# A change to a kernel

A Trainium2 kernel in Tile. Each change is traced through the code before it is run; then its result is given, and at the end why.

## The inputs

From the reference program:

~~~python
kernel_name = 'mk_gnn_resnorm_d4_gnn_r16_d47cf1'
~~~

The reference program's inputs, by name, type and shape:

~~~text
x: float32 [6250, 64]
src: int32 [106250]
dst: int32 [106250]
edge_type_16: int32 [106250]
edge_type_8: int32 [106250]
L0_gnn_weight: float32 [16, 64, 64]
L1_gnn_beta: float32 [1]
L2_gnn_W_l: float32 [64, 384]
L2_gnn_W_r: float32 [64, 384]
L2_gnn_att: float32 [6, 64]
L2_gnn_bias: float32 [64]
L3_gnn_W: float32 [2, 64, 64]
L3_gnn_coeff: float32 [8, 2]
L3_gnn_h_bias: float32 [64]
L3_gnn_loop_weight: float32 [64, 64]
~~~

## The kernel

This version passes the check below. Parts that the changes do not touch are left out, as marked.

~~~python
# ... lines 1 to 3 stand in the diff
import concourse.tile as tile
from concourse import mybir
from concourse.masks import make_identity
F32 = mybir.dt.float32
F16 = mybir.dt.float16
BF16 = mybir.dt.bfloat16
I32 = mybir.dt.int32
AF = mybir.ActivationFunctionType
OP = mybir.AluOpType
AX = mybir.AxisListType
PSUM = bass.MemoryType.PSUM
DRAM = bass.MemoryType.DRAM
N = 6250
E = 106250
D = 64
W = 125
NG = N // W
TJ = 18
EG = TJ * 128
RG = 7
RW = RG * TJ
NR = (NG + RG - 1) // RG
NT = NG * TJ
BS = 170
NB = E // BS
PAD = EG + 128
R0 = 16
R3 = 8
H = 6
BIG = 1e30
EPS = 1e-5
C1 = 130
SELU_S = 1.0507009873554804934193349852946
SELU_A = 1.6732632423543772848170429916717
LO = [0, 4, 10, 18, 24, 31, 38, 44, 51, 59, 66, 72, 80, 87, 94, 101, 108, 115]
HI = [11, 19, 28, 36, 44, 52, 61, 69, 76, 85, 92, 101, 109, 117, 124, 124, 124, 124]
WW = [(20, 24, 28, 32, 18)[j // 4] for j in range(TJ)]
WJ = [min(max((LO[j] + HI[j] + 1 - WW[j]) // 2, 0), W - WW[j]) for j in range(TJ)]
NQ = (TJ + 3) // 4
RUNS = [(0, 4, 0, 2), (4, 4, 22, 7), (8, 4, 49, 7), (12, 3, 79, 7), (15, 3, 93, 0)]
RJ = [w + d * t for _, n, w, d in RUNS for t in range(n)]
assert all(r <= w and w + n <= r + 32 and r + 32 <= W for r, w, n in zip(RJ, WJ, WW))
NBT = (NG + 3) // 4
NO = 6
TS = NBT + NO
# ... lines 49 to 54 stand in the diff
    p = np.arange(128)
    j = p % TJ
    c = np.zeros((128, 32), np.float32)
    c[:, 0] = 128 * j
    c[:, 1] = np.array(WJ)[j]
    c[:, 2] = (np.array(WJ) + np.array(WW))[j] - 1
    c[:, 5] = p
    for r in range(NR):
        c[:, 8 + r] = W * (RG * r + p // TJ)
    c[:NG, 16] = W * np.arange(NG)
    c[:, 3] = np.array(RJ)[j]
    c[64:, 4] = p[64:] % 32
    sel = np.zeros((W, TJ, 2, 64), np.float16)
    for t in range(TJ):
        for m in range(32):
            sel[RJ[t] + m, t, 0, m] = 1
            sel[RJ[t] + m, t, 1, 32 + m] = 1
    return {"c_col": c, "c_sel": sel}
def stage(inputs, small=False):
    f = {k: np.ascontiguousarray(np.asarray(v)) for k, v in inputs.items()}
    pad = np.zeros((PAD, 4), f["src"].dtype)
    pad[:, 1] = 1 << 20
    ed = np.stack([f["src"], f["dst"], f["edge_type_16"], f["edge_type_8"]], axis=1)
    a = {
        "x": f["x"],
        "edges": np.concatenate([ed, pad], axis=0),
        "dst": np.concatenate([f["dst"], pad[:512, 1]]),
# ... lines 82 to 103 left out
def bcast(ap, p):
    return bass.AP(tensor=ap.tensor, offset=ap.offset, ap=[[0, p]] + list(ap.ap))
def alloc(k):
    nc, i, cp = k.nc, k.i, k.cp
# ... lines 108 to 115 left out
    k.zero = cp.tile([1, 512], F16, name="zero")
    nc.vector.memset(k.zero, 0.0)
    k.sti = cp.tile([128, NR], I32, name="sti")
    k.idx = cp.tile([128, NT], I32, name="idx")
    k.rell = cp.tile([128, NG, 4 * NQ], F16, name="rell")
    nc.vector.memset(k.rell, -1.0)
# ... lines 122 to 129 left out
    k.slrow = k.dp.tile([NG, NBT * 128], F16, name="slrow")
    k.srrow = k.dp.tile([NG, SG], F16, name="srrow")
    k.relrow = k.dp.tile([NT, 128], F16, name="relrow")
    k.strow = k.dp.tile([NT, 128], BF16, name="strow")
# ... lines 134 to 141 left out
    k.tab1 = k.dp.tile([N, C1], F16, name="tab1")
    k.tab2 = k.dp.tile([N, 128], F16, name="tab2")
    k.tab3 = k.dp.tile([N, 128], F32, name="tab3")
def prologue(k):
    tc, nc, i = k.tc, k.nc, k.i
    c0 = k.c0
# ... lines 148 to 184 left out
    ad = k.dp.tile([NG], F32, name="ad")
# ... lines 186 to 198 left out
    st = c0.tile([128, NR], F32, name="st")
    nc.vector.tensor_scalar(st, a7, k.ccol[:, 0:1], float(E), op0=OP.add, op1=OP.min)
    nc.vector.tensor_scalar(st, st, 4.0, None, op0=OP.mult)
    nc.vector.tensor_copy(k.sti, st)
    k.key0 = c0.tile([128, NT], F32, name="key0")
def prep(k, r):
    nc, i, pp = k.nc, k.i, k.pp
    n = min(RW, NT - r * RW)
    t0 = r * RW
# ... lines 208 to 239 left out
    nc.sync.dma_start(k.relrow[t0:t0 + n], rw[:n])
    nc.sync.dma_start(k.strow[t0:t0 + n], sb[:n])
# ... lines 242 to 244 left out
    nc.vector.tensor_copy(k.idx[:, t0:t0 + n], pt[:, 0, :n])
    nc.vector.tensor_copy(k.rel[:, t0:t0 + n], pt[:, 1, :n])
    nc.vector.tensor_copy(k.key0[:, t0:t0 + n], pt[:, 2, :n])
    nc.vector.tensor_scalar(k.rell[:, r * RG:r * RG + n // TJ, :TJ],
# ... lines 249 to 257 left out
    nc.vector.tensor_scalar(v[:, 2, :n], k.rel[:, t0:t0 + n], 1.0, None, op0=OP.add)
    src, sg, tb = pt[:, 0, :n], f[:, 0, :n], f[:, 1, :n]
    nc.vector.tensor_scalar(sg, src, -(W - 1) / 2.0, 1.0 / W, op0=OP.add, op1=OP.mult)
    nc.vector.tensor_scalar(sg, sg, RND, -RND, op0=OP.add, op1=OP.add)
    nc.vector.tensor_copy(v[:, 0, :n], sg)
    nc.vector.scalar_tensor_tensor(v[:, 1, :n], sg, -float(W), src, op0=OP.mult, op1=OP.add)
# ... lines 264 to 267 left out
    nc.vector.tensor_scalar(c[:, 2, :n], k.rel[:, t0:t0 + n], 0.0, None, op0=OP.is_ge)
    nc.vector.scalar_tensor_tensor(c[:, 3, :n], sg, 1.0, c[:, 2, :n], op0=OP.add, op1=OP.mult)
def bucket(k, g):
    nc, wp = k.nc, k.bp
    r, t0 = divmod(g * TJ, RW)
    v = k.vals[r][:, :, t0:t0 + TJ]
    c = k.ecol[r][:, :, t0:t0 + TJ]
    ob = wp.tile([128, TJ, NG], F16, name="ob")
    nc.vector.tensor_tensor(ob, k.io[:, None, 1:NG + 1].to_broadcast([128, TJ, NG]),
                            c[:, 3, :, None].to_broadcast([128, TJ, NG]), op=OP.is_equal)
    C = [k.pc.tile([128, TJ // 2, NG], F32, name=f"C{h}", tag=f"c{h}") for h in range(2)]
    hj = TJ // 2
    for h in range(2):
        nc.tensor.matmul(C[h], k.tri, ob[:, h * hj:(h + 1) * hj], start=True, stop=False,
                         skip_group_check=True)
    for j in range(TJ - 1):
        for h in range(2):
            j0 = max(j + 1, h * hj)
            m = (h + 1) * hj - j0
            if m > 0:
                nc.tensor.matmul(C[h][:, j0 - h * hj:hj], k.one,
                                 ob[:, j:j + 1].to_broadcast([128, m, NG]), start=False,
                                 stop=False, skip_group_check=True)
# ... lines 291 to 317 left out
    nc.vector.scalar_tensor_tensor(to, to, float(NBT), c[:, 1], op0=OP.add, op1=OP.subtract)
# ... lines 319 to 324 left out
    nc.vector.tensor_tensor(ot, k.io[:, None, 1:TS + 1].to_broadcast([128, TJ, TS]),
                            ti[:, :, None].to_broadcast([128, TJ, TS]), op=OP.is_equal)
    yield
    ov4 = wp.tile([128, TJ, 4, TS], F16, name="ov4")
    for a in range(4):
        nc.vector.tensor_tensor(ov4[:, :, a], ot, v[:, a, :, None].to_broadcast([128, TJ, TS]),
# ... lines 331 to 333 left out
    for j in range(TJ):
        nc.scalar.activation(op[:, j], k.io[:, :128], AF.Abs, bias=pi[:, j:j + 1])
        if j % 6 == 5:
            nc.scalar.activation(op[:, j - 5:j + 1], op[:, j - 5:j + 1], AF.Relu, bias=1.0,
                                 scale=-1.0)
# ... lines 339 to 347 left out
    nc.vector.scalar_tensor_tensor(k.idx2[:, g], pl[:, 0, NBT:], float(W), pv[:, 0, NBT:],
# ... lines 349 to 355 left out
    nc.sync.dma_start(k.slrow[g].rearrange("(t p) -> t p", p=128), rw[:NBT])
    nc.sync.dma_start(k.srrow[g].rearrange("(t p) -> t p", p=128), rw[TS:])
    yield
def onehots(k, wp, rel, name, bufs=2):
    o = wp.tile([128, 5, W, 4], F16, name=name, bufs=bufs)
    k.nc.vector.tensor_tensor(
        o, k.io4[:, None].to_broadcast([128, 5, W, 4]),
        rel.rearrange("p (q t) -> p q t", t=4)[:, :, None, :].to_broadcast([128, 5, W, 4]),
        op=OP.is_equal)
    return o
def gather(k, g, table, cols, dt, tag):
    G = k.gp.tile([128, TJ, cols], dt, name=tag)
# ... lines 368 to 373 left out
def rsqrt(k, wp, out, v, eps):
# ... lines 375 to 378 left out
    nc.scalar.activation(c[:, 1:2], c[:, 1:2], AF.Exp, scale=-0.5)
# ... lines 380 to 391 left out
def layer0(k, g):
    nc, wp = k.nc, k.wp
    G0 = gather(k, g, k.i["x"], D, F32, "g0")
    for _ in range(10):
# ... lines 396 to 399 left out
    A = [k.pA.tile([128, 512], F32, name=f"A{b}", tag="a") for b in range(4)]
    for b in range(4):
        nc.tensor.matmul(A[b], k.zero[:, :128], k.zero, start=True, stop=False,
                         skip_group_check=True)
    for j in range(TJ):
# ... lines 405 to 409 left out
        b, o = divmod(w, 512)
        n0 = min(n, 512 - o)
        nc.tensor.matmul(A[b][:, o:o + n0], G[:, j].rearrange("p a d -> p (a d)"), oh[:, :n0],
                         start=False, stop=False, skip_group_check=True)
        if n0 < n:
            nc.tensor.matmul(A[b + 1][:, :n - n0], G[:, j].rearrange("p a d -> p (a d)"),
                             oh[:, n0:n], start=False, stop=False, skip_group_check=True)
# ... lines 417 to 419 left out
    for b in range(4):
        src = A[b].rearrange("p (d r) -> p r d", r=R0)
        nc.scalar.copy(S[:, :, 32 * b:32 * b + 32], src)
# ... lines 423 to 436 left out
    c = wp.tile([W, 4], F32, name="c1")
# ... lines 438 to 442 left out
    t = k.T1[:, g]
# ... lines 444 to 449 left out
def slot_loads(k, g, rows):
    nc, lp = k.nc, k.lp
    sl = lp.tile([W, NBT * 128], F16, name="sl")
# ... lines 453 to 463 left out
def layer1(k, g):
    nc, wp = k.nc, k.wp
    G = k.gp.tile([128, TS, C1], F16, name="g1")
    overflow(k, g, G[:, NBT:], k.tab1[:, :])
    sl, sr = slot_loads(k, g, True)
    for _ in range(3):
        yield
    os_ = wp.tile([W, NBT * 128], F16, name="os1")
    nc.vector.tensor_scalar(os_, sl, k.ccol[:W, 5:6], None, op0=OP.is_equal)
    x = k.xs[:, g, None, :].to_broadcast([W, 2, D])
# ... lines 474 to 486 left out
    for c0 in range(0, NBT, 3):
        c1 = min(NBT, c0 + 3)
        gp = k.pg.tile([128, 3, C1], F32, name="gps", tag="g")
        for t in range(c0, c1):
            for i in range(4):
                b = 4 * t + i
                o = gp[32 * i:32 * i + 32, t - c0]
                if b < NG:
                    nc.tensor.matmul(o, os_[:, 32 * b:32 * b + 32], k.T1[:, b], start=True,
                                     stop=True, skip_group_check=True)
                else:
                    nc.tensor.matmul(o, k.zero[:, :32], k.zero[:, :C1], start=True, stop=True,
                                     skip_group_check=True)
        nc.scalar.copy(G[:, c0:c1], gp[:, :c1 - c0])
        yield
    GT = wp.tile([128, TS, 128], F16, name="GT")
    for c0 in range(0, TS, 8):
        c1 = min(TS, c0 + 8)
        gp = k.pt.tile([128, 8, 128], F16, name="gpT", tag="t")
        for j in range(c0, c1):
            nc.tensor.transpose(gp[:, j - c0], G[:, j, 0:128], k.idh)
        if c0 == 8:
            nc.vector.tensor_copy(GT[:, c0:c1], gp[:, :c1 - c0])
        else:
            nc.scalar.copy(GT[:, c0:c1], gp[:, :c1 - c0])
# ... lines 512 to 537 left out
    nc.vector.tensor_mul(X, X, nr[:, :, None].to_broadcast([128, TS, D]))
    yield
    ag = k.pa.tile([W, D], F32, name="ag", tag="a")
    for c0 in range(0, TS, 4):
        c1 = min(TS, c0 + 4)
        pT = k.pT.tile([128, 4, 128], F32, name="pT", tag="p")
        for j in range(c0, c1):
            nc.tensor.transpose(pT[:, j - c0, :W], Pm[:, 128 * j:128 * j + 128], k.idf[:W, :W])
        ph = wp.tile([128, 4, W], F32, name="ph", bufs=3)
        nc.scalar.copy(ph[:, :c1 - c0], pT[:, :c1 - c0, :W])
        yield
        for j in range(c0, c1):
# ... lines 550 to 558 left out
    t = wp.tile([W, 128], F16, name="t2")
    nc.scalar.copy(t[:, 0:D], k.xs[:, g])
    nc.vector.tensor_sub(t[:, D:2 * D], k.xs[:, g], t[:, 0:D])
    nc.sync.dma_start(k.tab2[g * W:(g + 1) * W], t)
    yield
def setup2(k):
    nc, i, cp = k.nc, k.i, k.cp
    sel = k.pp.tile([W, TJ, 2, 64], F16, name="selh", bufs=1)
    nc.scalar.dma_start(sel, i["c_sel"])
    k.sel = cp.tile([W, TJ, 2, 64], BF16, name="sel")
    nc.vector.tensor_copy(k.sel, sel)
    wf = k.pp.tile([128, 3, H * D], F32, name="wf", bufs=1)
    nc.scalar.dma_start(wf[:, 0], i["wl"])
    nc.scalar.dma_start(wf[:, 1], i["wr"])
    ab = k.pp.tile([128, H * D], F32, name="ab", bufs=1)
    nc.scalar.dma_start(ab, bcast(i["att"], 128))
    nc.vector.tensor_add(wf[:, 2], wf[:, 0], wf[:, 1])
    k.WH = cp.tile([128, 3, 2, 440], F16, name="WH")
    nc.vector.memset(k.WH, 0.0)
    pr = k.pp.tile([128, H * D], F32, name="pr", bufs=1)
    v = k.pp.tile([128, 3, H], F32, name="v2s", bufs=1)
    for s in range(3):
        nc.scalar.copy(k.WH[:, s, 0, :H * D], wf[:, s])
        nc.vector.tensor_sub(k.WH[:, s, 1, :H * D], wf[:, s], k.WH[:, s, 0, :H * D])
        nc.vector.scalar_tensor_tensor(pr, wf[:, s], 0.2, ab, op0=OP.mult, op1=OP.mult)
        nc.vector.tensor_reduce(v[:, s], pr.rearrange("p (h f) -> p h f", h=H), axis=AX.X,
# ... lines 585 to 592 stand in the diff
    nc.vector.tensor_scalar(k.attc, k.attc, 0.8, None, op0=OP.mult)
    w3 = k.pp.tile([128, 3, D], F32, name="w3f", bufs=1)
    nc.scalar.dma_start(w3[:, 0:2], i["w3"])
    nc.scalar.dma_start(w3[:, 2], i["lw"])
    k.W3 = cp.tile([128, 2, 3 * D], F16, name="W3")
    w3 = w3.rearrange("p a d -> p (a d)")
    nc.vector.tensor_copy(k.W3[:, 0], w3)
    nc.vector.tensor_sub(k.W3[:, 1], w3, k.W3[:, 0])
    k.hb = cp.tile([W, D], F32, name="hb")
    nc.scalar.dma_start(k.hb, bcast(i["hb"], W))
    k.cof = cp.tile([128, 2 * R3], F32, name="cof")
    nc.scalar.dma_start(k.cof, bcast(i["coeff"], 128))
    k.b2 = cp.tile([W, D], F32, name="b2")
    nc.scalar.dma_start(k.b2, bcast(i["bias2"], W))
# ... lines 607 to 618 stand in the diff
class Blk:
    def __init__(self, k, s_, g, q):
        self.k, self.s_, self.g, self.q = k, s_, g, q
        self.js = list(range(4 * q, min(4 * q + 4, TJ)))
        self.n = 128 * len(self.js)
    def s1(self):
        k, s_, q, n, js = self.k, self.s_, self.q, self.n, self.js
        nc, wp, G = k.nc, k.wp, s_.G
        tp = k.pt.tile([128, 512], F16, name="tp", tag="t")
        for t, j in enumerate(js):
            nc.tensor.transpose(tp[:, 128 * t:128 * t + 128], G[:, j], k.idh)
        self.XT = XT = wp.tile([128, 512], F16, name="XT", bufs=3)
        nc.scalar.copy(XT[:, :n], tp[:, :n])
        nc.scalar.copy(s_.XO[:D, 512 * q:512 * q + n], tp[:D, :n])
        self.rs = []
    def s2(self, c):
        k, s_, n = self.k, self.s_, self.n
        nc, wp = k.nc, k.wp
        z = k.pz.tile([128, 512], F32, name="z", tag="z")
        nc.tensor.matmul(z[:, :n], k.WH[:, 0, 0, 128 * c:128 * c + 128], self.XT[:, :n],
                         start=True, stop=False, skip_group_check=True)
        for t, j in enumerate(self.js):
            nc.tensor.matmul(z[:, 128 * t:128 * t + 128], s_.GRW[:, j, 128 * c:128 * c + 128],
                             s_.XO[:, 128 * j:128 * j + 128], start=False,
                             stop=j == self.js[-1], skip_group_check=True)
        r = wp.tile([128, 512], F32, name="rs", bufs=6)
        nc.scalar.activation(r[:, :n], z[:, :n], AF.Relu)
        self.rs.append(r)
    def s3(self):
        k, s_ = self.k, self.s_
        for c in range(-2, 3):
            for t, j in enumerate(self.js):
                rows, o = quad(j)
                if c == -2:
                    lhs, rhs = k.WH[:, 0, 0, 384 + o:416 + o], self.XT[:, 128 * t:128 * t + 128]
                elif c == -1:
                    lhs, rhs = s_.GRW[:, j, 384 + o:416 + o], s_.XO[:, 128 * j:128 * j + 128]
                else:
# ... lines 657 to 673 stand in the diff
                          bass.AP(tensor=k.strow.tensor,
                                  offset=k.strow.offset + (g * TJ + q) * 128,
                                  ap=[[512, ns], [0, H], [1, 128]]))
    xp = k.pt.tile([128, 128], F16, name="xp", tag="t")
# ... lines 678 to 684 stand in the diff
    gw = wp.tile([W, 2, 440], F16, name="gw")
# ... lines 686 to 691 stand in the diff
        for s in range(2):
            nc.sync.dma_start(s_.GRW[D + 32 * s:D + 32 * s + 32, j:j + n],
                              bass.AP(tensor=grt.tensor, offset=grt.offset + w * 880 + s * 440,
# ... lines 695 to 701 stand in the diff
        for s in range(2):
# ... lines 703 to 709 stand in the diff
                         skip_group_check=True)
    for s in range(2):
        nc.tensor.matmul(es[96:128], k.WH[:, 2, s, 408:440], xw, start=s == 0, stop=s == 1,
# ... lines 713 to 733 stand in the diff
        spv = bass.AP(tensor=sp.tensor, offset=sp.offset + 6 * o,
                      ap=[list(sp.ap[0]), [6, s], [32, q], [1, H]])
        nc.vector.tensor_copy(MCv[:, o:o + s, :q, 0:H], spv)
        nc.vector.tensor_sub(MCv[:, o:o + s, :q, H:2 * H], spv, MCv[:, o:o + s, :q, 0:H])
    yield
# ... lines 739 to 749 stand in the diff
    nc.vector.tensor_add(m2, MS[:, :, 0:H], MS[:, :, H:2 * H])
    pb = wp.tile([W, 2], F32, name="pb")
    nc.vector.tensor_scalar(pb, MS[:, :, 12], -1.0, BIG, op0=OP.add, op1=OP.mult)
    nc.vector.tensor_add(m2, m2, pb[:, :, None].to_broadcast([W, 2, H]))
    m1 = wp.tile([W, H], F32, name="m1")
    nc.vector.tensor_max(m1, m2[:, 0], m2[:, 1])
    nc.vector.tensor_max(m1, m1, en[:, 0])
    nm = wp.tile([W, 2, H], BF16, name="nm")
    nc.vector.tensor_scalar(nm[:, 0], m1, -1.0, None, op0=OP.mult)
    nc.vector.scalar_tensor_tensor(nm[:, 1], m1, -1.0, nm[:, 0], op0=OP.mult, op1=OP.subtract)
    yield
    np_ = k.pt.tile([128, TJ, H], F32, name="np", tag="t")
    for j in range(TJ):
# ... lines 763 to 769 stand in the diff
    yield
    for j in range(TJ):
# ... lines 772 to 782 stand in the diff
        ppv = bass.AP(tensor=pp_.tensor, offset=pp_.offset + 6 * o,
                      ap=[list(pp_.ap[0]), [6, s], [32, q], [1, H]])
        nc.vector.tensor_scalar(pf[:, 4 * o:4 * o + s * q].rearrange("p (s q) h -> p s q h", q=q),
                                ppv, 3e4, None, op0=OP.min)
    ph = wp.tile([128, TJ, 12], F16, name="ph2")
    nc.vector.tensor_copy(ph[:, :, 0:H], pf[:, :TJ])
    nc.vector.tensor_sub(ph[:, :, H:12], pf[:, :TJ], ph[:, :, 0:H])
    yield
    ag = [k.pa.tile([128, 512], F32, name=f"ag{s}", tag="a") for s in range(2)]
    den = ag[1][:12, 256:384]
    for t in (ag[0], ag[1]):
        nc.tensor.matmul(t[:, :510], k.zero[:, :128], k.zero[:, :510], start=True, stop=False,
                         skip_group_check=True)
    for q in range(NQ):
        js = list(range(4 * q, min(4 * q + 4, TJ)))
        nt = len(js)
        n = WW[js[0]]
        oh = wp.tile([128, 4, 32, H], F16, name="oh6")
        for t, j in enumerate(js):
# ... lines 802 to 810 stand in the diff
                             stop=False, skip_group_check=True)
            for s in range(2):
                d0 = min(max(85 - w, 0), n)
                if d0:
                    nc.tensor.matmul(ag[0][:, 6 * w:6 * (w + d0)], G[:, j], po[s][:, t, :d0],
                                     start=False, stop=False, skip_group_check=True)
                if d0 < n:
                    nc.tensor.matmul(ag[1][:, 6 * (w + d0 - 85):6 * (w + n - 85)], G[:, j],
                                     po[s][:, t, d0:n], start=False, stop=False,
                                     skip_group_check=True)
        yield
    A = wp.tile([128, 2, H, W], F16, name="A2")
    for s, (d0, d1) in enumerate(((0, 85), (85, W))):
        src = ag[s][:, :6 * (d1 - d0)].rearrange("p (d h) -> p h d", h=H)
        nc.scalar.copy(A[:, 0, :, d0:d1], src)
        nc.vector.tensor_sub(A[:, 1, :, d0:d1], src, A[:, 0, :, d0:d1])
    ds_ = wp.tile([12, 128], F32, name="ds")
    nc.vector.tensor_copy(ds_, den)
# ... lines 829 to 834 stand in the diff
    nc.vector.scalar_tensor_tensor(dn[:, 0:H], dn[:, 0:H], 1e-16, dn[:, H:12], op0=OP.add,
                                   op1=OP.add)
# ... lines 837 to 843 stand in the diff
                         stop=s == 1)
    o = k.pt.tile([W, H, D], F32, name="o2", tag="t")
    for h in range(H):
        for n_, (s, s2) in enumerate(((0, 0), (0, 1), (1, 0), (1, 1))):
            nc.tensor.matmul(o[:, h], A[:, s, h], k.WH[:, 0, s2, D * h:D * h + D], start=n_ == 0,
                             stop=n_ == 3)
    yield
# ... lines 851 to 856 stand in the diff
    nc.vector.tensor_scalar(v[:, 1], v[:, 0], 0.0, None, op0=OP.min)
    nc.scalar.activation(v[:, 1], v[:, 1], AF.Exp)
# ... lines 859 to 864 stand in the diff
    yield
    x = k.xs[:, g]
    xh = wp.tile([W, 2, D], F16, name="xh3")
    nc.scalar.copy(xh[:, 0], x)
# ... lines 869 to 880 stand in the diff
    nc.vector.tensor_copy(k.Y[:, g, 0], y32)
# ... lines 882 to 923 stand in the diff
    with k.tc.tile_pool(name="cf", bufs=2) as p:
        for b in range(2):
            c = k.c2[:, b].rearrange("p g t -> p (g t)")
            for v in range(R3):
                co = k.cof[:, 2 * v + b:2 * v + b + 1]
                t = p.tile([128, NG * TS], F32, name="cft") if v else c
                nc.vector.tensor_scalar(t, et, float(v), co, op0=OP.is_equal, op1=OP.mult)
                if v:
                    nc.vector.tensor_add(c, c, t)
def layer3(k, g):
    nc, wp = k.nc, k.wp
    Go = k.gp.tile([128, NO, 128], F32, name="go")
    overflow(k, g, Go, k.tab3[:, :])
    sl = slot_loads(k, g, False)
    for _ in range(2):
        yield
    os_ = wp.tile([W, NBT * 128], F16, name="os1")
    nc.vector.tensor_scalar(os_, sl, k.ccol[:W, 5:6], None, op0=OP.is_equal)
    od = onehots(k, wp, k.rel2[:, g], "od")
    ms = wp.tile([128, TS, D], F32, name="ms")
    mh = wp.tile([128, TS, 2, D], F16, name="mh")
    A = k.pa.tile([W, 128], F32, name="A3", tag="a")
    yield
    for c0 in range(0, TS, 4):
        c1 = min(TS, c0 + 4)
        if c0 < NBT:
            gp = k.pg.tile([128, 4, 128], F32, name="g3p", tag="g")
        for t in range(c0, min(c1, NBT)):
            for i in range(4):
                b = 4 * t + i
                o = gp[32 * i:32 * i + 32, t - c0]
                if b < NG:
                    for h in range(2):
                        nc.tensor.matmul(o, os_[:, 32 * b:32 * b + 32], k.Y[:, b, h],
                                         start=h == 0, stop=h == 1, skip_group_check=True)
# ... lines 959 to 970 stand in the diff
        for t in range(c0, c1):
            nc.tensor.matmul(A, od[:, t // 4, :, t % 4], mh[:, t].rearrange("p a d -> p (a d)"), start=t == 0,
                             stop=t == TS - 1)
        yield
    y = wp.tile([W, D], F32, name="y")
    nc.vector.tensor_add(y, k.xs[:, g], A[:, 0:D])
    nc.vector.tensor_add(y, y, A[:, D:2 * D])
    yield
# ... lines 979 to 994 stand in the diff
    ne = (e + 127) // 128
    with ExitStack() as ctx:
        cp = ctx.enter_context(tc.tile_pool(name="gcp", bufs=1))
        wp = ctx.enter_context(tc.tile_pool(name="gwp", bufs=1))
        ps = ctx.enter_context(tc.tile_pool(name="gps", bufs=1, space=PSUM))
        dp = ctx.enter_context(tc.tile_pool(name="gdp", bufs=1, space=DRAM))
        tabs = [dp.tile([nd * 128, D + 2], F32, name=f"gtab{a}") for a in range(2)]
        io = cp.tile([128, 128], F32, name="gio")
        nc.gpsimd.iota(io, pattern=[[1, 128]], base=0, channel_multiplier=0,
                       allow_small_or_imprecise_dtypes=True)
        idf = cp.tile([128, 128], F32, name="gidf")
        make_identity(nc, idf)
        w0 = cp.tile([D, R0, D], F32, name="gw0")
        nc.sync.dma_start(w0.rearrange("p r o -> p (r o)"), i["w0"][0:D])
        wl = cp.tile([D, 2, H * D], F32, name="gwl")
        nc.sync.dma_start(wl[:, 0], i["wl"][0:D])
        nc.sync.dma_start(wl[:, 1], i["wr"][0:D])
        att = cp.tile([128, H * D], F32, name="gatt")
        nc.sync.dma_start(att, bcast(i["att"], 128))
        b2 = cp.tile([128, D], F32, name="gb2")
        nc.sync.dma_start(b2, bcast(i["bias2"], 128))
        w3 = cp.tile([D, 2, D], F32, name="gw3")
        nc.sync.dma_start(w3, i["w3"][0:D])
        cof = cp.tile([128, 2 * R3], F32, name="gcof")
        nc.sync.dma_start(cof, bcast(i["coeff"], 128))
        hb = cp.tile([128, D], F32, name="ghb")
# ... lines 1021 to 1096 left out
        def max_tile(heads, oh, at):
            ng = wp.tile([128, 128], F32, name="gng")
            nc.vector.tensor_scalar(ng, oh, -1.0, BIG, op0=OP.add, op1=OP.mult)
            for h in range(heads):
                m = wp.tile([128, 128], F32, name="gm")
                nc.vector.scalar_tensor_tensor(m, oh, at[:, h:h + 1], ng, op0=OP.mult, op1=OP.add)
# ... lines 1103 to 1137 left out
        def sum0(tab, dv):
            nc.vector.memset(acc, 0.0)
            with tc.For_i(0, ne * 128, 128) as ev:
                ef, xs, oh, _ = edge(tab, ev, False)
# ... lines 1142 to 1150 left out
        def sum3(tab, dv):
            nc.vector.memset(acc, 0.0)
            with tc.For_i(0, ne * 128, 128) as ev:
                ef, xs, oh, _ = edge(tab, ev, False)
# ... lines 1155 to 1183 left out
        def update2(x, y):
# ... lines 1185 to 1196 left out
            nc.vector.scalar_tensor_tensor(v[:, 0], v[:, 0], 1.0 / H, b2, op0=OP.mult, op1=OP.add)
# ... lines 1198 to 1213 left out
        for L in range(4):
            src, dst = tabs[L % 2], tabs[1 - L % 2]
            nc.vector.memset(base, 0.0)
            with tc.For_i(0, nd * 128, 128) as dv:
                (sum0, sum1, sum2, sum3)[L](src, dv)
                xr = wp.tile([128, D + 2], F32, name="gxr")
                nc.sync.dma_start(xr, src[bass.ds(dv, 128)])
# ... lines 1221 to 1231 left out
def flag(k):
    nc = k.nc
    with k.tc.tile_pool(name="fl", bufs=1) as p, \
            k.tc.tile_pool(name="flps", bufs=1, space=PSUM) as ps:
# ... lines 1236 to 1247 left out
        nc.vector.tensor_reduce(c[:, 2:3], k.cnt, axis=AX.X, op=OP.add)
        nc.vector.tensor_reduce(c[:, 3:4], k.lost[:, :k.ng], axis=AX.X, op=OP.add)
        ch = p.tile([128, 4], F16, name="fch")
        nc.vector.tensor_copy(ch, c)
        ones = p.tile([128, 1], F16, name="fo")
        nc.vector.memset(ones, 1.0)
        s = ps.tile([1, 4], F32, name="fs")
        nc.tensor.matmul(s, ones, ch, start=True, stop=True)
        f = p.tile([1, 4], F32, name="ff")
        nc.vector.tensor_copy(f, s)
        nc.vector.tensor_add(f[:, 3:4], f[:, 3:4], f[:, 0:1])
        nc.vector.tensor_add(f[:, 3:4], f[:, 3:4], f[:, 1:2])
        nc.vector.tensor_scalar(f[:, 2:3], f[:, 2:3], float(E), None, op0=OP.not_equal)
        nc.vector.tensor_add(f[:, 3:4], f[:, 3:4], f[:, 2:3])
        nc.vector.tensor_scalar(k.flag, f[:, 3:4], 1.0, None, op0=OP.min)
def run0(k, ng):
    tc = k.tc
    with tc.tile_pool(name="c0", bufs=1) as k.c0, \
            tc.tile_pool(name="ps0", bufs=2, space=PSUM) as k.ps, \
            tc.tile_pool(name="pA0", bufs=4, space=PSUM) as k.pA, \
            tc.tile_pool(name="pc0", bufs=1, space=PSUM) as k.pc, \
            tc.tile_pool(name="pp", bufs=2) as k.pp, tc.tile_pool(name="bp0", bufs=2) as k.bp, \
            tc.tile_pool(name="gp0", bufs=3) as k.gp, tc.tile_pool(name="wp0", bufs=2) as k.wp:
        prologue(k)
        for _ in prep(k, 0):
            pass
        def group(g):
# ... lines 1275 to 1285 stand in the diff
    with tc.tile_pool(name="gp1", bufs=3) as k.gp, tc.tile_pool(name="lp1", bufs=2) as k.lp, \
            tc.tile_pool(name="wp1", bufs=2) as k.wp, \
            tc.tile_pool(name="pg1", bufs=2, space=PSUM) as k.pg, \
            tc.tile_pool(name="pt1", bufs=1, space=PSUM) as k.pt, \
# ... lines 1290 to 1296 stand in the diff
        setup2(k)
    coeffs(k)
    with tc.tile_pool(name="gp2", bufs=4) as k.gp, tc.tile_pool(name="wp2", bufs=2) as k.wp, \
            tc.tile_pool(name="pz2", bufs=2, space=PSUM) as k.pz, \
# ... lines 1301 to 1314 stand in the diff
    with tc.tile_pool(name="cp", bufs=1) as k.cp, tc.tile_pool(name="dp", bufs=1, space=DRAM) as k.dp:
        nc.scalar.preload_act_table_set("natural_log_exp_and_others")
        alloc(k)
        with tc.tile_pool(name="t1", bufs=1) as tp:
            k.T1 = tp.tile([W, NG, C1], F16, name="T1")
            run0(k, ng)
            flag(k)
            if layers > 1:
                run1(k, ng)
        if layers > 2:
            with tc.tile_pool(name="y3", bufs=1) as tp:
                k.Y = tp.tile([W, NG, 2, 128], F16, name="Y")
                k.c2 = tp.tile([128, 2, NG, TS], F32, name="c2")
                run2(k, ng)
                if layers > 3:
                    run3(k, ng)
        if "dbg" in o:
            k.nc.sync.dma_start(o["dbg"].rearrange("(g p) d -> p g d", p=W)[:, :ng], k.xs[:, :ng])
        if "cnt" in o:
            k.nc.sync.dma_start(o["cnt"], k.cnt)
def body(tc, i, o, ng=NG, layers=4):
    k = K()
    k.tc, k.nc, k.i, k.o = tc, tc.nc, i, o
    with tc.tile_pool(name="flagp", bufs=1) as fp:
        k.flag = fp.tile([1, 1], I32, name="flag")
        fast(k, ng, layers)
        if layers == 4:
# ... lines 1342 to 1344 left out
def kernel(**inputs):
    import concourse.bacc as bacc
    from concourse.bass_utils import run_bass_kernel_spmd
# ... lines 1348 to 1356 left out
~~~

## The check

Each version is built for the chip and then run in the instruction-level simulator with its race detector on. The run must end, and the outputs must be finite and agree with the reference within bounds. A version can fail by a data race, a semaphore race, a deadlock, NaN or inf, wrong values, a read of memory that it has not written, or a refusal by the build. The simulator fills memory that was never written with NaN and refuses most reads of bytes that still belong to an earlier tile. Tile gives a tile its slot at its first write; tiles of one tag take their slots in the order in which the code first writes them, while other ready work may be reordered; a deadlock over slots is found when the kernel is built. The race detector takes semaphore waits and drains, with what follows from them, as order. Queue order serves between TensorE's matmuls and transposes, except in the row-tile case below; on another engine it does not order a compute instruction's write after an earlier compute instruction's read, whatever the distance. It also counts as data races, when nothing orders them, two engines on one PSUM bank and 32-partition quadrant, reads included; two matmuls from different row tiles of one tiling mode into one bank and quadrant; and two Pool instructions in which different Q7 cores both read or both write the same 16 partitions, the cores being counted from each operand's start partition. A wait on an engine's compute instruction covers its earlier compute instructions. Most reads of SBUF or PSUM bytes last written under another tensor's name are refused, padding included.

## Change 1, to the kernel above

~~~diff
--- before.py
+++ after.py
@@ -1,3 +1,4 @@
+import heapq
 import numpy as np
 from contextlib import ExitStack
 import concourse.bass as bass
@@ -49,6 +50,12 @@
 SG = TS * 128
 CAP = 32
 RND = 12582912.0
+P1, T1 = 14, None
+P3, T3 = 6, None
+ACT0 = (1, 3)
+P2 = 20
+T2 = [[3, 8, 11, 15, 19], [20, 24, 28, 32, 36], [24 + 4 * (i // 3) + i % 3 for i in range(15)],
+      [31, 35, 39, 43, 47], [48 + i for i in range(60)]]
 class K:
     pass
 def consts_np():
@@ -585,8 +592,10 @@
                                 op=OP.add)
         nc.vector.tensor_copy(k.WH[:, s, 0, H * D + 24:H * D + 24 + H], v[:, s])
         nc.vector.tensor_sub(k.WH[:, s, 1, H * D + 24:H * D + 24 + H], v[:, s], k.WH[:, s, 0, H * D + 24:H * D + 24 + H])
-    k.GRW = [cp.tile([128, TJ, 440], F16, name=f"GRW{b}") for b in range(2)]
-    for t in k.GRW:
+    k.rot = {}
+    k.held = set()
+    k.rot["GRW"] = [cp.tile([128, TJ, 440], F16, name=f"GRW{b}") for b in range(2)]
+    for t in k.rot["GRW"]:
         nc.vector.tensor_copy(t[:D], k.WH[:D, 0, 1, None, :].to_broadcast([D, TJ, 440]))
     k.attc = cp.tile([128, 3, 56], F32, name="attc")
     nc.scalar.dma_start(k.attc, i["attc"])
@@ -607,12 +616,12 @@
     k.io6 = cp.tile([128, W, H], F16, name="io6")
     nc.gpsimd.iota(k.io6, pattern=[[1, W], [0, H]], base=0, channel_multiplier=0,
                    allow_small_or_imprecise_dtypes=True)
-    k.MC = [cp.tile([128, 4 * NQ, 13], BF16, name=f"MC{b}") for b in range(2)]
-    for t in k.MC:
+    k.rot["MC"] = [cp.tile([128, 4 * NQ, 13], BF16, name=f"MC{b}") for b in range(2)]
+    for t in k.rot["MC"]:
         nc.vector.memset(t, 1.0)
-    k.NM = [cp.tile([128, TJ, 56], BF16, name=f"NM{b}") for b in range(2)]
-    k.SB = [cp.tile([128, 128], BF16, name=f"SB{b}") for b in range(3)]
-    for t in k.NM + k.SB:
+    k.rot["NM"] = [cp.tile([128, TJ, 56], BF16, name=f"NM{b}") for b in range(2)]
+    k.rot["SB"] = [cp.tile([128, 128], BF16, name=f"SB{b}") for b in range(3)]
+    for t in k.rot["NM"] + k.rot["SB"]:
         nc.vector.memset(t, 0.0)
 def quad(j):
     return slice(32 * (j % 4), 32 * (j % 4) + 32), 24 - 6 * (j // 4)
@@ -657,17 +666,22 @@
                     lhs, rhs = k.attc[:, c, o:o + 32], self.rs[c][:, 128 * t:128 * t + 128]
                 k.nc.tensor.matmul(s_.eT[rows], lhs, rhs, start=False, stop=False,
                                    skip_group_check=True)
-def layer2_start(k, g):
+def take(k, g, name):
+    b = g % len(k.rot[name])
+    assert (name, b) not in k.held
+    k.held.add((name, b))
+    return k.rot[name][b]
+def release(k, g, name):
+    k.held.remove((name, g % len(k.rot[name])))
+def layer2_start(k, g, s_):
     nc, wp = k.nc, k.wp
-    s_ = K()
     s_.G = gather(k, g, k.tab2[:, :], 128, F16, "g2")
     own = wp.tile([W, 128], F16, name="own")
     nc.sync.dma_start(own, k.tab2[g * W:(g + 1) * W])
     relb = wp.tile([128, EG], F16, name="relb", bufs=1)
     nc.sync.dma_start(relb[D:], bcast(k.relrow[g * TJ:(g + 1) * TJ].rearrange("t e -> (t e)"), D))
     s_.XO = wp.tile([128, EG], F16, name="XO", bufs=3)
-    s_.GRW = k.GRW[g % 2]
-    s_.SB = k.SB[g % 3]
+    s_.SB = take(k, g, "SB")
     for q in range(4):
         ns = (TJ - q + 3) // 4
         nc.sync.dma_start(s_.SB[32 * q:32 * q + 6 * ns],
@@ -678,7 +692,7 @@
     nc.tensor.transpose(xp[:, :W], own, k.idh[:W, :W])
     s_.xw = xw = wp.tile([128, W], F16, name="xw", bufs=3)
     nc.scalar.copy(xw, xp[:, :W])
-    yield s_
+    yield
     gp = k.pt.tile([W, 440], F32, name="grp", tag="t")
     for s in range(2):
         nc.tensor.matmul(gp, xw, k.WH[:, 1, s], start=s == 0, stop=s == 1)
@@ -686,6 +700,7 @@
     nc.scalar.copy(gw[:, 0], gp)
     nc.vector.tensor_sub(gw[:, 1], gp, gw[:, 0])
     grt = k.grt[g % 2]
+    s_.GRW = take(k, g, "GRW")
     nc.sync.dma_start(grt, gw)
     j = 0
     for _, n, w, d in RUNS:
@@ -695,7 +710,7 @@
                                       ap=[[880, 32], [880 * d, n], [1, 440]]))
         j += n
     nc.vector.tensor_scalar(s_.XO[D:], relb[D:], k.ccol[D:, 4:5], None, op0=OP.is_equal)
-    yield s_
+    yield
     rz = []
     for c in range(3):
         zs = k.pz.tile([128, W], F32, name="zs", tag="z")
@@ -703,7 +718,7 @@
             nc.tensor.matmul(zs, k.WH[:, 2, s, 128 * c:128 * c + 128], xw, start=s == 0, stop=s == 1)
         rz.append(wp.tile([128, W], F32, name=f"rz{c}"))
         nc.scalar.activation(rz[c], zs, AF.Relu)
-    yield s_
+    yield
     es = k.pt.tile([128, W], F32, name="es", tag="t")
     for c in range(3):
         nc.tensor.matmul(es[32 * c:32 * c + 32], k.attc[:, c, 24:56], rz[c], start=True, stop=True,
@@ -713,21 +728,24 @@
                          skip_group_check=True)
     ess = wp.tile([128, W], F32, name="ess")
     nc.scalar.copy(ess, es)
-    yield s_
+    yield
     ep = k.pt.tile([W, 128], F32, name="ep", tag="t")
     nc.tensor.transpose(ep, ess, k.idf)
     s_.en = wp.tile([W, 2, H], F32, name="en", bufs=3)
     nc.vector.tensor_reduce(s_.en[:, 0], ep.rearrange("p (c h) -> p h c", c=4)[:, 0:H], axis=AX.X,
                             op=OP.add)
-    yield s_
 def layer2_end(k, g, s_):
     nc, wp = k.nc, k.wp
     G, XO, eT, en, xw = s_.G, s_.XO, s_.eT, s_.en, s_.xw
+    ol = onehots(k, wp, k.rell[:, g], "ol", 1)
+    yield
     SC = wp.tile([128, 128], F32, name="SC")
     nc.vector.tensor_tensor_scan(SC, s_.SB, eT, -BIG, OP.add, OP.max)
+    release(k, g, "SB")
     sp = k.pt.tile([128, 128], F32, name="sp", tag="t")
     nc.tensor.transpose(sp, SC, k.idf)
-    MC = k.MC[g % 2]
+    yield
+    MC = take(k, g, "MC")
     MCv = MC.rearrange("p (s q) h -> p s q h", q=4)
     for s, q in ((4, 4), (1, 2)):
         o = 0 if s == 4 else 4
@@ -739,11 +757,11 @@
     MP = k.pt.tile([W, 2, 13], F32, name="MP", tag="t")
     nc.tensor.matmul(MP, k.zero[:, :W], k.zero[:, :26], start=True, stop=False,
                      skip_group_check=True)
-    ol = onehots(k, wp, k.rell[:, g], "ol", 1)
-    yield
     for j in range(TJ):
         nc.tensor.matmul(MP[:, j % 2], ol[:, j // 4, :, j % 4], MC[:, j], start=False, stop=False,
                          skip_group_check=True)
+    release(k, g, "MC")
+    yield
     MS = wp.tile([W, 2, 13], F32, name="MS")
     nc.vector.tensor_copy(MS, MP)
     m2 = wp.tile([W, 2, H], F32, name="m2")
@@ -763,7 +781,8 @@
         for s in range(2):
             nc.tensor.matmul(np_[D:, j], k.sel[:, j, s], nm[:, s], start=s == 0, stop=s == 1,
                              skip_group_check=True)
-    NM = k.NM[g % 2]
+    yield
+    NM = take(k, g, "NM")
     nc.vector.tensor_copy(NM[D:, :, 24:30], np_[D:])
     nc.vector.tensor_sub(en[:, 1], en[:, 0], m1)
     nc.scalar.activation(en[:, 1], en[:, 1], AF.Exp)
@@ -772,11 +791,13 @@
         rows, o = quad(j)
         nc.tensor.matmul(eT[rows], NM[D:, j, o:o + 32], XO[D:, 128 * j:128 * j + 128], start=False,
                          stop=j >= TJ - 4, skip_group_check=True)
+    release(k, g, "NM")
     PT = wp.tile([128, 128], F32, name="PT")
     nc.scalar.activation(PT, eT, AF.Exp)
     yield
     pp_ = k.pt.tile([128, 128], F32, name="pp2", tag="t")
     nc.tensor.transpose(pp_, PT, k.idf)
+    yield
     pf = wp.tile([128, 4 * NQ, H], F32, name="pf")
     for s, q in ((4, 4), (1, 2)):
         o = 0 if s == 4 else 4
@@ -802,9 +823,11 @@
             nc.vector.tensor_scalar(oh[:, t, :n], k.io6[:, WJ[j]:WJ[j] + n],
                                     k.rel[:, g * TJ + j:g * TJ + j + 1], None, op0=OP.is_equal)
         po = [wp.tile([128, 4, 32, H], F16, name=f"po{s}") for s in range(2)]
+        yield
         for s in range(2):
             pv = ph[:, js[0]:js[0] + nt, None, H * s:H * s + H].to_broadcast([128, nt, n, H])
             nc.vector.tensor_tensor(po[s][:, :nt, :n], oh[:, :nt, :n], pv, op=OP.mult)
+        yield
         for t, j in enumerate(js):
             w = WJ[j]
             nc.tensor.matmul(den[:, w:w + n], ph[:, j], oh[:, t, :n, 0], start=False,
@@ -829,6 +852,7 @@
     yield
     dp = k.pt.tile([128, 12], F32, name="dp", tag="t")
     nc.tensor.transpose(dp, ds_, k.idf[:12, :12])
+    yield
     dn = wp.tile([W, 12], F32, name="dn")
     nc.vector.tensor_copy(dn, dp[:W])
     nc.vector.tensor_add(dn[:, 0:H], dn[:, 0:H], en[:, 1])
@@ -837,7 +861,6 @@
     nc.vector.reciprocal(dn[:, H:12], dn[:, 0:H])
     nc.vector.tensor_scalar(dn[:, 0:H], dn[:, H:12], 1.0 / H, None, op0=OP.mult)
     nc.vector.tensor_mul(dn[:, H:12], dn[:, 0:H], en[:, 1])
-    yield
     gs = k.pt.tile([W, H, D], F32, name="gs", tag="t")
     for s in range(2):
         nc.tensor.matmul(gs.rearrange("p h f -> p (h f)"), xw, k.WH[:, 0, s, :H * D], start=s == 0,
@@ -851,6 +874,7 @@
     ox = wp.tile([W, 2 * H, D], F32, name="ox", bufs=1)
     nc.vector.tensor_mul(ox[:, H:], gs, dn[:, H:12, None].to_broadcast([W, H, D]))
     nc.vector.tensor_mul(ox[:, 0:H], o, dn[:, 0:H, None].to_broadcast([W, H, D]))
+    yield
     v = wp.tile([W, 4, D], F32, name="v2v")
     nc.vector.tensor_reduce(v[:, 0], ox.rearrange("p h f -> p f h"), axis=AX.X, op=OP.add)
     nc.vector.tensor_add(v[:, 0], v[:, 0], k.b2)
@@ -859,6 +883,7 @@
     nc.vector.tensor_scalar(v[:, 2], v[:, 0], 0.0, SELU_S, op0=OP.max, op1=OP.mult)
     nc.vector.tensor_scalar(v[:, 1], v[:, 1], -1.0, SELU_S * SELU_A, op0=OP.add, op1=OP.mult)
     nc.vector.tensor_add(v[:, 3], v[:, 1], v[:, 2])
+    yield
     y = wp.tile([W, D], F32, name="y")
     nc.vector.tensor_add(y, v[:, 3], k.xs[:, g])
     ln(k, wp, y, k.xs[:, g])
@@ -869,12 +894,14 @@
     nc.vector.tensor_sub(xh[:, 1], x, xh[:, 0])
     tp = k.pt.tile([128, 128], F16, name="tp3", tag="t")
     nc.tensor.transpose(tp[:, :W], xh.rearrange("p a d -> p (a d)"), k.idh[:W, :W])
+    yield
     xT = wp.tile([128, W], F16, name="xT3")
     nc.scalar.copy(xT, tp[:, :W])
     yield
     yp = k.pt.tile([W, 3 * D], F32, name="yp3", tag="t")
     for s in range(2):
         nc.tensor.matmul(yp, xT, k.W3[:, s], start=s == 0, stop=s == 1)
+    yield
     y32 = wp.tile([W, 128], F32, name="y32")
     nc.scalar.copy(y32, yp[:, 0:128])
     nc.vector.tensor_add(k.xs[:, g], x, yp[:, 128:192])
@@ -882,42 +909,29 @@
     nc.vector.tensor_sub(k.Y[:, g, 1], y32, k.Y[:, g, 0])
     nc.vector.tensor_add(k.xs[:, g], k.xs[:, g], k.hb)
     nc.sync.dma_start(k.tab3[g * W:(g + 1) * W], y32)
-def layer2(k, ng):
-    k.grt = [k.dp.tile([W, 2, 440], F16, name=f"grt{a}") for a in range(2)]
-    eq = {}
-    b1 = b2 = None
-    ends = []
-    def end():
-        if ends and next(ends[0], 0) == 0:
-            ends.pop(0)
-    start = layer2_start(k, 0)
-    for _ in range(NQ):
-        st = next(start)
-    for u in range(ng * NQ + 2):
-        g, q = divmod(u, NQ)
-        if q == 0 and g < ng:
-            cur = st
-            start = layer2_start(k, g + 1) if g + 1 < ng else None
-            cur.eT = k.pe.tile([128, 128], F32, name="eT", tag="e")
-            k.nc.tensor.matmul(cur.eT, k.zero[:, :128], k.zero[:, :128], start=True, stop=False,
-                               skip_group_check=True)
-        b0 = Blk(k, cur, g, q) if g < ng else None
-        if b0:
-            b0.s1()
-        for c in range(3):
-            if b1:
-                b1.s2(c)
-            end()
-        if b2:
-            b2.s3()
-            if b2.q == NQ - 1:
-                ends.append(layer2_end(k, b2.g, b2.s_))
-        if start and g < ng:
-            st = next(start)
-        b1, b2 = b0, b1
-        end()
-    while ends:
-        end()
+def layer2(k, g):
+    s_ = K()
+    blocks = []
+    def step1():
+        for q in range(NQ):
+            blocks.append(Blk(k, s_, g, q))
+            blocks[q].s1()
+            yield
+    def step2():
+        for q in range(NQ):
+            for c in range(3):
+                blocks[q].s2(c)
+                yield
+    def step3():
+        s_.eT = k.pe.tile([128, 128], F32, name="eT", tag="e")
+        k.nc.tensor.matmul(s_.eT, k.zero[:, :128], k.zero[:, :128], start=True, stop=False,
+                           skip_group_check=True)
+        for q in range(NQ):
+            blocks[q].s3()
+            if q < NQ - 1:
+                yield
+        release(k, g, "GRW")
+    return [layer2_start(k, g, s_), step1(), step2(), step3(), layer2_end(k, g, s_)]
 def coeffs(k):
     nc = k.nc
     et = k.et2.rearrange("p g t -> p (g t)")
@@ -959,12 +973,23 @@
                 else:
                     nc.tensor.matmul(o, k.zero[:, :32], k.zero[:, :128], start=True, stop=True,
                                      skip_group_check=True)
-        for t in range(c0, c1):
-            src = gp[:, t - c0] if t < NBT else Go[:, t - NBT]
-            tm = wp.tile([128, D], F32, name="tm3", bufs=4)
-            nc.scalar.activation(tm, src[:, 0:D], AF.Copy, scale=k.c2[:, 0, g, t:t + 1])
-            nc.vector.scalar_tensor_tensor(ms[:, t], src[:, D:2 * D], k.c2[:, 1, g, t:t + 1], tm,
-                                           op0=OP.mult, op1=OP.add)
+        n = c1 - c0
+        t0 = wp.tile([128, 4, D], F32, name="tm0")
+        t1 = wp.tile([128, 4, D], F32, name="tm1")
+        for a, b in ((c0, min(c1, NBT)), (max(c0, NBT), c1)):
+            if a < b:
+                src = gp[:, a - c0:b - c0] if a < NBT else Go[:, a - NBT:b - NBT]
+                for t in range(a, b):
+                    nc.scalar.activation(t1[:, t - c0], src[:, t - a, D:2 * D], AF.Copy,
+                                         scale=k.c2[:, 1, g, t:t + 1])
+                    if c0 // 4 in ACT0:
+                        nc.scalar.activation(t0[:, t - c0], src[:, t - a, 0:D], AF.Copy,
+                                             scale=k.c2[:, 0, g, t:t + 1])
+                if c0 // 4 not in ACT0:
+                    nc.vector.tensor_mul(t0[:, a - c0:b - c0], src[:, :, 0:D],
+                                         k.c2[:, 0, g, a:b, None].to_broadcast([128, b - a, D]))
+        yield
+        nc.vector.tensor_add(ms[:, c0:c1], t0[:, :n], t1[:, :n])
         yield
         nc.scalar.copy(mh[:, c0:c1, 0], ms[:, c0:c1])
         nc.vector.tensor_sub(mh[:, c0:c1, 1], ms[:, c0:c1], mh[:, c0:c1, 0])
@@ -979,16 +1004,23 @@
     ln(k, wp, y, k.xs[:, g])
     nc.sync.dma_start(k.o["y"][g * W:(g + 1) * W], k.xs[:, g])
     yield
-def pipeline(n, make, period):
-    gens, g, tick = [], 0, 0
-    while g < n or gens:
-        if tick % period == 0 and g < n:
-            gens.append(make(g))
+def pipeline(n, make, period, ticks=None):
+    heap = []
+    def put(g, th, gen, p):
+        t = p
+        if ticks:
+            t = ticks[th][min(p, len(ticks[th]) - 1)]
+        heapq.heappush(heap, (g * period + t, g, th, p, gen))
+    g = 0
+    tick = 0
+    while heap or g < n:
+        while g < n and (not heap or heap[0][0] >= g * period):
+            for th, gen in enumerate(make(g)):
+                put(g, th, gen, 0)
             g += 1
-        for gen in list(gens):
-            if next(gen, 0) == 0:
-                gens.remove(gen)
-        tick += 1
+        _, gg, th, p, gen = heapq.heappop(heap)
+        if next(gen, 0) != 0:
+            put(gg, th, gen, p + 1)
 def general(k, n, e):
     tc, nc, i = k.tc, k.nc, k.i
     nd = (n + 127) // 128
@@ -1275,11 +1307,7 @@
             gens = [layer0(k, g), bucket(k, g)]
             if g % RG == 2 and g // RG + 1 < NR:
                 gens.append(prep(k, g // RG + 1))
-            while gens:
-                for gen in list(gens):
-                    if next(gen, 0) == 0:
-                        gens.remove(gen)
-                yield
+            return gens
         pipeline(ng, group, 10)
 def run1(k, ng):
     tc = k.tc
@@ -1290,7 +1318,7 @@
             tc.tile_pool(name="pS1", bufs=2, space=PSUM) as k.pS, \
             tc.tile_pool(name="pT1", bufs=2, space=PSUM) as k.pT, \
             tc.tile_pool(name="pa1", bufs=1, space=PSUM) as k.pa:
-        pipeline(ng, lambda g: layer1(k, g), 14)
+        pipeline(ng, lambda g: [layer1(k, g)], P1, T1)
 def run2(k, ng):
     tc = k.tc
     with tc.tile_pool(name="pp2", bufs=1) as k.pp:
@@ -1301,14 +1329,15 @@
             tc.tile_pool(name="pt2", bufs=2, space=PSUM) as k.pt, \
             tc.tile_pool(name="pe2", bufs=2, space=PSUM) as k.pe, \
             tc.tile_pool(name="pa2", bufs=2, space=PSUM) as k.pa:
-        layer2(k, ng)
+        k.grt = [k.dp.tile([W, 2, 440], F16, name=f"grt{a}") for a in range(2)]
+        pipeline(ng, lambda g: layer2(k, g), P2, T2)
 def run3(k, ng):
     tc = k.tc
     with tc.tile_pool(name="gp3", bufs=3) as k.gp, tc.tile_pool(name="lp3", bufs=2) as k.lp, \
             tc.tile_pool(name="wp3", bufs=2) as k.wp, \
             tc.tile_pool(name="pg3", bufs=3, space=PSUM) as k.pg, \
             tc.tile_pool(name="pa3", bufs=2, space=PSUM) as k.pa:
-        pipeline(ng, lambda g: layer3(k, g), 6)
+        pipeline(ng, lambda g: [layer3(k, g)], P3, T3)
 def fast(k, ng, layers):
     tc, nc, o = k.tc, k.nc, k.o
     k.ng, k.vals, k.ecol = ng, {}, {}
~~~

### Trace

1. Hunks in order.
 - Import of heapq; constants P1, P3, ACT0, P2=20 and T2, five tick lists.
 - `k.GRW/MC/NM/SB` move into `k.rot`, with `k.held`; the tiles are unchanged.
 - `take`/`release`: Python assertions over rotation index g % len.
 - `layer2_start` gets s_ as an argument and yields nothing useful; GRW is taken in its second phase.
 - `layer2_end`: ol moves first, more yields, one yield before gs removed. PSUM tag "t" (pool pt2, bufs=2) is touched throughout.
 - `layer2` becomes five generators; eT on tag "e".
 - `layer3`: t0/t1 replace tm, with ACT and DVE reads of gp.
 - `pipeline`: a heap ordered by g*period + tick, group, thread, phase.
 - run0, run1, run2, run3 call it.

2. `pipeline` without ticks. For run0, t = p, so phase p of group g is issued at 10g + p, ties by g then thread. The old loop ran every live group once a tick in group order, each group stepping its generators in order. Groups enter when `heap[0][0] >= g * period`, so no item with an earlier key is overtaken. Emission for run0, run1 and run3 is the same.

3. Do the Python objects exist when used in run2? Start phases of group g sit at 20g + 3, 8, 11, 15, 19. step1 runs at 20, 24, 28, 32, 36 (G set at 3, XO[D:] at 8). step2 runs at 24+4q+c; block q of step1 was at 20+4q. step3 block q runs at 31+4q; `rs` of block q is complete at 26+4q. End starts at 48; eT's last score write is at 47 and en at 19. Every attribute is set first.

4. Do the `take` assertions fire? GRW: taken at 8, released at 47; group g+2 takes it at 48. SB: 3 buffers, taken at 3, released in end's second phase at 49; g+3 takes at 63. MC: taken at 50, released at 51. NM: taken at 54, released at 55. None fires; GRW holds by one tick.

5. Phases of `layer2_end`, counted by its yields from tick 48: ol 48; SC and sp 49; MC 50; MP 51; MS to nm 52; np 53; NM 54; eT and PT 55; pp2 56; pf and ph 57; the five q trips take three ticks each, 58 to 72; A and ds 73; dp 74; dn, gs and o 75 (the yield before gs is removed); ox 76; the rest follows.

6. Rotating tiles with `bufs`, against those ticks. XT, bufs=3: written at 20+4q, last read at 31+4q; the third later block writes at 32+4q. It fits. rs, bufs=6, two blocks: the block two later starts at 32+4q, after 31+4q. XO, bufs=3: first written at 8, last read at 55; g+3 writes at 68. en, bufs=3: written at 19, last read at 75 (`nc.vector.tensor_mul(dn[:, H:12], dn[:, 0:H], en[:, 1])`); g+3 writes at 79. G of gp2, bufs=4: 3 to 72, with g+4 at 83.

7. xw: `s_.xw = xw = wp.tile([128, W], F16, name="xw", bufs=3)`, first written by `nc.scalar.copy(xw, xp[:, :W])` at tick 3. Its last reader is in end: `nc.tensor.matmul(gs.rearrange("p h f -> p (h f)"), xw, k.WH[:, 0, s, :H * D], ...` at tick 75. For groups 0 to 3 the first writes are at 3, 23, 43 and 63. Three slots are held by groups 0, 1 and 2, so xw(3) at 63 needs xw(0) released, which happens only after gs(0), issued at 75. The question is whether ready work can be pulled forward past it.

8. Following that. gs(0) is a tile of tag "t": `gs = k.pt.tile([W, H, D], F32, name="gs", tag="t")`. Tiles of that tag are first written in code order. Between 63 and 75 group 3's start reaches its second phase at 60+8 = 68: `gp = k.pt.tile([W, 440], F32, name="grp", tag="t")`, whose first write is `nc.tensor.matmul(gp, xw, k.WH[:, 1, s], ...)` with xw(3). So grp(3) must be written before gs(0) in tag order, and grp(3) reads xw(3).

9. The cycle: xw(3) waits for the slot of xw(0); xw(0) is released after the gs(0) matmul; gs(0) gets a "t" slot only after grp(3) is first written; grp(3) needs xw(3). Reordering cannot break it, since each edge is data, slot or tag order. Besides, xp(3) keeps one of the two "t" slots, because its reader is the blocked copy.

10. Does the old code contradict this count? There xw(g+3) was emitted at the end of trip 5(g+2) = 5g+10. End of g was appended in trip 5g+6, with one step that trip and four in each later trip. gs was then its fourteenth step: steps 1, 2–5, 6–9, 10–13 fill trips 5g+6 to 5g+9, and step 14 falls in the first `end()` of trip 5g+10, before `next(start)` of that trip. So gs came first, just; the new ticks turn the order round by 12.

11. Tag "a": ag(g) runs 58 to 73 and ag(g+1) starts at 78; two tiles, two buffers. Tag "e": eT 31 to 55, g+2 at 71. Other "t" tiles (sp, MP, np, pp2, dp) live one tick and their readers need no later "t" tile, so they free themselves.

12. `layer3`: t0 and t1 [128, 4, D] are written in range a..b before `t0[:, :n]` is read. At c0 spanning NBT=13 (12 to 15) the first range reads gp column 0 and the second Go from 0. ScalarE and VectorE both read gp's bank, and Tile serializes same-bank pairs of two engines. The tensor_mul has one PSUM input, since c2 is in SBUF. This closes.

13. Weighing: the xw slot cycle is a matter of code order, reached at group 3 of 50, and independent of timing. It would be met while the kernel is built, before any value is computed. No earlier fault was found. The forecast is a deadlock over slots in layer 2, between xw (bufs=3) and PSUM tag "t".

Verdict before the run: it deadlocks (chance of passing: 8 in 100).

### Result

The version deadlocked.

~~~text
DeadlockException: Deadlock detected!
Tile ol_29693 (needed by I-29694, InstTensorTensor from kernel.py::368) is waiting for a slot of tag 'ol' (without tag= or offset=, a tile's tag is its name) of pool 'wp2' (bufs=1); all of that tag's slots are held by ol_29030.
Tile xw_28950 (needed by I-28951, InstTensorCopy from kernel.py::694) is waiting for a slot of tag 'xw' (without tag= or offset=, a tile's tag is its name) of pool 'wp2' (bufs=3); all of that tag's slots are held by xw_27968, xw_28089, xw_28436.
Tile XO_29606 (needed by I-29728, InstTensorScalarPtr from kernel.py::712) is waiting for a slot of tag 'XO' (without tag= or offset=, a tile's tag is its name) of pool 'wp2' (bufs=3); all of that tag's slots are held by XO_28082, XO_28429, XO_28943.
Tile relb_30267 (needed by I-30268, InstDMACopy from kernel.py::682) is waiting for a slot of tag 'relb' (without tag= or offset=, a tile's tag is its name) of pool 'wp2' (bufs=1); all of that tag's slots are held by relb_29604.
Tile own_30928 (needed by I-30929, InstDMACopy from kernel.py::680) is waiting for a slot of tag 'own' (without tag= or offset=, a tile's tag is its name) of pool 'wp2' (bufs=2); all of that tag's slots are held by own_29602, own_30265.
Tile oh6_29615 (needed by I-29616, InstTensorScalarPtr from kernel.py::823) is waiting for a slot of tag 'oh6' (without tag= or offset=, a tile's tag is its name) of pool 'wp2' (bufs=2); all of that tag's slots are held by oh6_29410, oh6_29487.
Tile eT_29794 (needed by I-29795, InstMatmult from kernel.py::927) is waiting for a slot of tag 'e' of pool 'pe2' (bufs=2); all of that tag's slots are held by eT_28560, eT_29131.
Tile ag0_30069 (needed by I-30071, InstMatmult from kernel.py::815) is waiting for a slot of tag 'a' of pool 'pa2' (bufs=2); all of that tag's slots are held by ag0_29406, ag1_29407.
[cut]
~~~

## Trying a fix

Steps 7 to 9 found it: xw_28950, group 3's, waits on bufs=3 while xw_27968, group 0's, is kept for gs, queued in tag t behind grp. The other printed waits follow; the message is cut. A repair supplies a fourth xw slot: the next reuse, tick 83, follows 75.

~~~diff
--- before.py
+++ after.py
@@ -691,5 +691,5 @@
     xp = k.pt.tile([128, 128], F16, name="xp", tag="t")
     nc.tensor.transpose(xp[:, :W], own, k.idh[:W, :W])
-    s_.xw = xw = wp.tile([128, W], F16, name="xw", bufs=3)
+    s_.xw = xw = wp.tile([128, W], F16, name="xw", bufs=4)
     nc.scalar.copy(xw, xp[:, :W])
     yield
~~~

With four slots xw(3) is written at once, so grp(3) and then gs(0) can follow. The slot adds 250 bytes a partition before padding, against an SBUF total that left-out lines hide. In tag t, es falls between gs and ox, but ox needs no later t tile. Layer 3 may now show itself: od is rewritten at 14 and A3 at 17, before their last reads at 17 and 18; those readers seem to wait on nothing of the later group. Chance of passing: 79 in 100.

The patched version passed the check.

The run confirms that a fourth xw slot cures the fault, and that the changed layer 3 passes too, without more slots; the patched version was not run on a chip. The patch adds no order and keeps the change whole, giving up only 250 bytes a partition before padding. The tick lists in `T2` are another place to mend, by issuing gs before the xw three groups on, with less overlap between groups.

## Why change 1 failed

The rule that decides is the check's: tiles of one tag are first written in code order, so a reader that releases a ring slot must not queue in a shared tag behind a consumer of the tile that waits for that slot. Before the change the old loop ran gs in the first `end()` of a trip, ahead of the `next(start)` that emitted the xw three groups later.

On a chip. The build stops while the instructions are being ordered, so no program exists and nothing reaches a chip.

The trace in hindsight. Steps 7 to 9 decided it, and step 10 holds: the old gs is the fourteenth end step. Step 2 is false where it says "Emission for run0, run1 and run3 is the same": the heap keeps the order, but `layer3` gains a `yield` before the `tensor_add` into ms, so run3's phases shift. Step 12 looks at t0, t1, gp, Go and c2 only. By the longer phases od, ms and A3 are reused before their last reads in code order, yet those readers wait on nothing of the later group, and the patched version passed. Step 6's count for en, 79 against 75, stands with three slots.

To carry over. When a software pipeline is retimed by a tick table, compare each rotating tile's last read with the first write that reuses its slot. If the reuse is issued first, check whether that last reader waits, by data, slot or tag order, on anything that needs the new tile; here it queued behind the new tile's consumer in a shared tag.
